# A change to a kernel

A Trainium2 kernel in raw Bass. Each change is traced through the code before it is run; then its result is given, and at the end why.

## The inputs

From the reference program:

~~~python
kernel_name = 'mk_sandwich_d2_jaxref_r8_4a3301'
~~~

The reference program's inputs, by name, type and shape:

~~~text
L0_attn_x: float32 [2, 1024, 128]
L0_attn_Wq: float32 [512, 128]
L0_attn_Wk: float32 [512, 128]
L0_attn_Wv: float32 [1024, 128]
L0_ffn_gate_w: float32 [8, 128]
L0_ffn_w1: float32 [8, 128, 128]
L0_ffn_b1: float32 [8, 128]
L0_ffn_w2: float32 [8, 128, 128]
L0_ffn_b2: float32 [8, 128]
L0_ffn_w3: float32 [8, 128, 128]
L0_ffn_b3: float32 [8, 128]
L0_ffn_sw1: float32 [256, 128]
L0_ffn_sw2: float32 [256, 128]
L0_ffn_sw3: float32 [128, 256]
L1_attn_Wq: float32 [128, 128]
L1_attn_bq: float32 [128]
L1_attn_Wk: float32 [128, 128]
L1_attn_bk: float32 [128]
L1_attn_Wv: float32 [128, 128]
L1_attn_bv: float32 [128]
L1_attn_Wo: float32 [128, 128]
L1_attn_bo: float32 [128]
L1_ffn_wqkv: float32 [2, 128, 1536]
L1_ffn_q_scale: float32 [2, 64]
L1_ffn_k_scale: float32 [2, 64]
L1_ffn_wo: float32 [2, 512, 128]
L1_ffn_ln_g: float32 [2, 128]
L1_ffn_ln_b: float32 [2, 128]
L1_ffn_w1: float32 [2, 128, 682]
L1_ffn_b1: float32 [2, 682]
L1_ffn_w2: float32 [2, 341, 128]
L1_ffn_b2: float32 [2, 128]
~~~

## The kernel

This version passes the check below. Parts that the changes do not touch are left out, as marked.

~~~python
from contextlib import ExitStack
import concourse.bass as bass
from concourse import mybir
F32 = mybir.dt.float32
BF16 = mybir.dt.bfloat16
U32 = mybir.dt.uint32
ALU = mybir.AluOpType
ACT = mybir.ActivationFunctionType
AX_X = mybir.AxisListType.X
P = 128
D = 128
BATCH, SEQ = 2, 1024
TOK = BATCH * SEQ
TILES = TOK // P
QT = SEQ // P
CH = 512
NCH = TOK // CH
# ... lines 18 to 20 left out
PAIRS = H0 // 2
E0, HE, I0 = 8, 128, 256
H1, HD1 = 16, 8
GROUPS = H1 // 4
STRIP = 32
DEPTH, H2, HD2, WIN = 2, 8, 64, 64
INNER = H2 * HD2
QK = 8.0
HID = int(D * 4 * 2 / 3)
ARENA = 15360
NPB = 4
class Chain:
    def __init__(self, eng, sem, base=0):
        self.eng, self.sem, self.base, self.n = eng, sem, base, 0
# ... lines 35 to 39 left out
    def step(self, ins):
        self.link(ins)
        self.settle()
def build(nc, a, out, UNTIL=4):
    with ExitStack() as ctx:
        def sb(name, shape, dt=F32):
            return ctx.enter_context(nc.sbuf_tensor(name, shape, dt))
        def sem(name):
            return ctx.enter_context(nc.semaphore(name))
        x_sb = sb("x_sb", [P, TILES, D])
        xn = sb("xn", [P, TILES, D])
        xT = sb("xT", [P, TOK])
        yT = sb("yT", [P, TOK])
        ident = sb("ident", [P, P])
# ... lines 54 to 58 left out
        ps = ctx.enter_context(nc.psum_tensor("ps", [P, 8, CH], F32))
        q_st = sb("q_st", [P, SEQ])
        k_st = sb("k_st", [P, SEQ])
        v_st = sb("v_st", [P, QT, 256])
        probs = sb("probs", [P, NPB, SEQ])
        probsT = sb("probsT", [P, 2, QT, CH])
        negmax = sb("negmax", [P, 2 * STRIP])
        rowsum = sb("rowsum", [P, 2 * STRIP])
        rrow = sb("rrow", [P, 2 * STRIP])
# ... lines 68 to 75 stand in the diff
        def carve(at, *shape):
            n = 1
            for x in shape:
                n *= x
            v = arena[:, at:at + n]
            if len(shape) > 1:
                names = "abcd"[:len(shape)]
                v = v.rearrange(f"p ({' '.join(names)}) -> p {' '.join(names)}",
                                **{c: x for c, x in zip(names[1:], shape[1:])})
            return v, at + n
        fnat, at = carve(0, 30, P)
        gnat = sb("gnat", [STRIP, P])
        fT, at = carve(at, E0 + 1, 3, P)
        swT, at = carve(at, 6, P)
# ... lines 90 to 92 left out
        sel_f, at = carve(at, E0, 2, P)
        sel_f = sel_f[0:STRIP]
        sel, at = carve(at, (E0 + 1) * P)
# ... lines 96 to 101 left out
        e_sel = work2[0:STRIP, 2304:2560].bitcast(BF16).rearrange("p (s n c) -> p s n c", s=2, n=2)
        ws = probsT[:, :, :, :].rearrange("p a k c -> p (a k) c")
        e_xs, e_mask, e_h, e_t3, e_t = (ws[:, 2 * i:2 * i + 2, :] for i in range(5))
        e_sg, e_sh = ws[:, 10:12, :], ws[:, 12:14, :]
        gw = probs[:, 0, :].rearrange("p (n t e) -> p n t e", t=TILES, e=E0)
# ... lines 107 to 127 stand in the diff
        M1 = [(0, P), (P, P), (2 * P, HID - 2 * P)]
        SUB = P // WIN
        w4qkv = work2[:, :].rearrange("p (l n) -> p l n", l=DEPTH)
        w4o = w0v[:, 0:4, :].rearrange("p s c -> p (s c)").rearrange("p (l n c) -> p l n c", l=DEPTH, c=P)
        b4 = sb("b4", [P, DEPTH, 9])
# ... lines 133 to 135 left out
        rot_c, at = carve(0, TILES, 2, HD2)
        rot_s, at = carve(at, TILES, 2, HD2)
        base_c, at = carve(at, QT, 2, HD2)
        base_s, at = carve(at, QT, 2, HD2)
        mask_f, at = carve(at, 2, P)
        hT, at = carve(at, WIN + TOK)
        l_qkv, at = carve(at, 3 * INNER)
        l_o, at = carve(at, 4, P)
        l_up, at = carve(at, 2 * HID)
        l_down, at = carve(at, 3, P)
        w4up, at = carve(at, DEPTH, 2 * HID)
        w4down, at = carve(at, DEPTH, 3, P)
        qk_scale, at = carve(at, DEPTH, 2, HD2)
        hq, at = carve(at, 2, P)
        hv, at = carve(at, 2, P + WIN)
# ... lines 151 to 174 left out
        s_ld_c = sem("s_ld_c")
        s_ld_z = sem("s_ld_z")
# ... lines 177 to 182 left out
        s_xT = sem("s_xT")
# ... lines 184 to 230 left out
        s_e_x3 = sem("s_e_x3")
        s_e_h = sem("s_e_h")
        s_e_t3 = sem("s_e_t3")
# ... lines 234 to 248 stand in the diff
        s_c_negmax = sem("s_c_negmax")
        s_c_exp = sem("s_c_exp")
        s_c_transA = sem("s_c_transA")
        s_c_transB = sem("s_c_transB")
        s_c_evA = sem("s_c_evA")
        s_c_evB = sem("s_c_evB")
        s_c_pv = sem("s_c_pv")
        s_c_o = sem("s_c_o")
        s_c_rr = sem("s_c_rr")
        s_c_rrp = sem("s_c_rrp")
        s_c_rT = sem("s_c_rT")
        s_c_bc = sem("s_c_bc")
        s_c_oT = sem("s_c_oT")
        s_c_bp = sem("s_c_bp")
        s_c_by = sem("s_c_by")
# ... lines 264 to 306 left out
        s_f_a = sem("s_f_a")
        s_f_ge = sem("s_f_ge")
        s_f_u = sem("s_f_u")
# ... lines 310 to 315 stand in the diff
            for b in range(BATCH):
                sp.dma_start(x_sb[:, b * QT:(b + 1) * QT, :],
                             a["L0_attn_x"][b].rearrange("(t p) d -> p t d", p=P)).then_inc(s_ld_x, 16)
            sp.dma_start(ident[:, :], a["c_ident"]).then_inc(s_ld_w0, 16)
            sp.dma_start(wnat[:, 0:4, :], a["L0_attn_Wq"].rearrange("(n p) d -> p n d", p=P)).then_inc(s_ld_w0, 16)
            sp.dma_start(wnat[:, 4:8, :], a["L0_attn_Wk"].rearrange("(n p) d -> p n d", p=P)).then_inc(s_ld_w0, 16)
            sp.dma_start(wnat[:, 8:16, :], a["L0_attn_Wv"].rearrange("(n p) d -> p n d", p=P)).then_inc(s_ld_w0, 16)
            for i, w in enumerate(("L0_ffn_w1", "L0_ffn_w2", "L0_ffn_w3")):
                sp.dma_start(fnat[:, 8 * i:8 * i + 8, :], a[w].rearrange("e h d -> h e d")).then_inc(s_ld_f, 16)
            sp.dma_start(fnat[:, 24:26, :], a["L0_ffn_sw1"].rearrange("(n p) d -> p n d", p=P)).then_inc(s_ld_f, 16)
            sp.dma_start(fnat[:, 26:28, :], a["L0_ffn_sw2"].rearrange("(n p) d -> p n d", p=P)).then_inc(s_ld_f, 16)
            sp.dma_start(fnat[:, 28:30, :], a["L0_ffn_sw3"].rearrange("d (n i) -> d n i", n=2)).then_inc(s_ld_f, 16)
            for i, w in enumerate(("L0_ffn_gate_w", "L0_ffn_b1", "L0_ffn_b2", "L0_ffn_b3")):
# ... lines 329 to 336 stand in the diff
            sp.dma_start(b3o[:, :], a["L1_attn_bo"].rearrange("(d o) -> d o", o=1)).then_inc(s_ld_c, 16)
            sp.wait_ge(s_ld_z, 1)
            for j in range(4):
# ... lines 340 to 352 stand in the diff
            sp.dma_start(mask_f, a["c_mask"]).then_inc(s_ld_r, 16)
            sp.dma_start(w4up[:, :, :], a["L1_ffn_w1"].rearrange("l d n -> d l n")).then_inc(s_ld_d, 16)
            for l in range(DEPTH):
                for m, (r, n) in enumerate(M1):
                    sp.dma_start(w4down[0:n, l, m, :], a["L1_ffn_w2"][l, r:r + n, :]).then_inc(s_ld_d, 16)
                    for part in range(2):
                        sp.dma_start(b4[0:n, l, 3 * part + m:3 * part + m + 1],
                                     a["L1_ffn_b1"][l, HID * part + r:HID * part + r + n]
                                     .rearrange("(d o) -> d o", o=1)).then_inc(s_ld_d, 16)
                for m, w in enumerate(("L1_ffn_b2", "L1_ffn_ln_g", "L1_ffn_ln_b")):
                    sp.dma_start(b4[:, l, 6 + m:7 + m], a[w][l].rearrange("(d o) -> d o", o=1)).then_inc(s_ld_d, 16)
                for m, w in enumerate(("L1_ffn_q_scale", "L1_ffn_k_scale")):
                    sp.dma_start(qk_scale[:, l, m, :], a[w][l].partition_broadcast(P)).then_inc(s_ld_d, 16)
            sp.wait_ge(s_res, UNTIL)
            for b in range(BATCH):
                sp.dma_start(out[b].rearrange("(t p) d -> p t d", p=P),
                             x_sb[:, b * QT:(b + 1) * QT, :]).then_inc(s_out, 16)
            sp.wait_ge(s_out, 16 * BATCH)
# ... lines 371 to 382 left out
        def _(pe):
# ... lines 384 to 423 left out
            def a_proj_v(b, m):
                pe.wait_ge(s_a_q, m)
                for half, done in ((0, s_a_projv0), (1, s_a_projv1)):
                    if half:
                        pe.wait_ge(s_a_k, m)
                    for i in range(4):
                        kt = 4 * half + i
# ... lines 431 to 439 left out
            with pe.Fori(0, PAIRS) as p:
                for b in range(BATCH):
                    n0 = 2 * NU * p + NU * b
                    m = 2 * p + b
                    def scores(u):
                        r, qt = R0 * (u // QT), u % QT
                        if u == 0:
                            pe.wait_ge(s_a_q, m + 1)
                            pe.wait_ge(s_a_k, m + 1)
                            pe.wait_ge(s_a_v0, m + 1)
                        elif u == 1:
                            pe.wait_ge(s_a_v1, m + 1)
                        else:
                            pe.wait_ge(s_a_exp, n0 + u - 1)
                        for n in range(2):
                            ins = pe.matmul(ps[:, 2 * (u % 2) + n, :], q_st[r:r + R0, qt * P:(qt + 1) * P],
                                            k_st[r:r + R0, n * CH:(n + 1) * CH], start=True, stop=True)
                        ins.then_inc(s_a_scores, 1)
# ... lines 458 to 572 left out
                    if k >= 1:
                        down(k - 1)
                down(2 * NCH - 1)
# ... lines 576 to 629 stand in the diff
                        pe.wait_ge(s_c_evA, n0 + u + 1)
                        for kt in range(min(4, qt + 1)):
                            ins = pe.transpose(ps[:, 4, kt * P:(kt + 1) * P],
# ... lines 633 to 692 stand in the diff
            with pe.Fori(0, DEPTH) as l:
                T0 = TILES * l
                def proj_qk(t, par):
# ... lines 696 to 704 left out
                def step(t, par):
# ... lines 706 to 817 left out
        def _(dve):
            ch = Chain(dve, s_dve)
# ... lines 820 to 835 left out
            def norm_out(k):
# ... lines 837 to 841 left out
                for t in range(TILES):
                    ch.link(dve.tensor_scalar(xn[:, t, :], ps[:, t // 4, (t % 4) * P:(t % 4 + 1) * P],
                                              mv[:, t, 0:1], rstd[:, t:t + 1], ALU.subtract, ALU.mult))
# ... lines 845 to 854 stand in the diff
            dve.sem_inc(s_a_oadd, 1)
            dve.wait_ge(s_ld_x, 16 * BATCH)
            norm_in(0)
            for g, dst in enumerate((w0q[:, 0:4, :], w0k[:, 0:4, :], w0v[:, 0:2, :], w0v[:, 2:4, :])):
                dve.wait_ge(s_w0p, g + 1)
                ch.link(dve.tensor_copy(dst, ps[:, 4 + g, :].rearrange("p (n c) -> p n c", n=dst.shape[1])))
            ch.settle()
# ... lines 862 to 884 left out
            dve.memset(yT[:, :], 0.0).then_inc(s_a_ozero, 1)
            def a_evac_k(m):
                dve.wait_ge(s_a_projk, m)
                dve.tensor_copy(k_st[:, :].rearrange("p (n c) -> p n c", n=2), ps[:, 2:4, :]).then_inc(s_a_k, 1)
# ... lines 889 to 895 left out
            with dve.Fori(0, PAIRS) as p:
                for b in range(BATCH):
# ... lines 898 to 904 left out
                    def rrecip(u):
                        dve.wait_ge(s_a_exp, n0 + u + 1)
                        dve.reciprocal(rrow[:, u:u + 1], rowsum[:, u:u + 1]).then_inc(s_a_rrow, 1)
# ... lines 908 to 966 left out
            dve.sem_inc(s_G, 1)
# ... lines 968 to 977 left out
            with dve.Fori(0, E0 // 2) as i:
# ... lines 979 to 987 left out
                for k in range(2 * NCH):
# ... lines 989 to 999 left out
                    dve.scalar_tensor_tensor(out=e_t[:, k % 2, :], in0=ps[:, 7, :], scalar=e_b[:, s, 1:2],
                                             in1=e_t3[:, k % 2, :], op0=ALU.add, op1=ALU.mult)\
# ... lines 1002 to 1004 left out
                    if k == NCH + 1:
                        e_weights(0, 2 * i + 2, s_e_wA)
            norm_out(1)
# ... lines 1008 to 1031 stand in the diff
                        dve.wait_ge(s_c_scores, n0 + u + 1)
                        if u >= 2:
                            dve.wait_ge(s_c_exp, n0 + u - 1)
                        dve.sem_inc(s_c_go, 1)
                        s2 = ps[:, 2 * (u % 2):2 * (u % 2) + 2, :].rearrange("p n c -> p (n c)")[:, 0:w]
                        dve.tensor_tensor_reduce(c_sb[:, u % 2, 0:w], s2, c_T[:, j, SEQ - w:SEQ], 1.0, -3.0e38,
                                                 ALU.add, ALU.max, cmax[:, u:u + 1]).then_inc(s_c_bias, 1)
                        dve.wait_ge(s_c_bias, n0 + u + 1)
                        dve.tensor_scalar(negmax[:, u:u + 1], cmax[:, u:u + 1], -1.0, None, ALU.mult)\
                           .then_inc(s_c_negmax, 1)
                    def copy_out(u):
                        j, qt = u % 4, u // 4
                        if qt >= 4:
                            dve.wait_ge(s_c_transB, h0 + u - CU // 2 + 1)
                            dve.tensor_copy(c_pT[:, qt % 2, j, 4:qt + 1, :],
                                            ps[:, 5, 0:(qt - 3) * P].rearrange("p (k c) -> p k c", c=P))\
                               .then_inc(s_c_evB, 1)
                    for u in range(CU):
# ... lines 1050 to 1063 stand in the diff
            ch.link(dve.tensor_copy(ident_b[:, :], ident[:, :]))
            ch.link(dve.memset(hT[:, :], 0.0))
            ch.link(dve.memset(d_kT[:, :, :, :], 0.0))
            dve.wait_ge(s_ld_r, 16 * 3)
            ch.link(dve.tensor_copy(mask_b, mask_f[:, 1:2, :].to_broadcast([P, TILES, P])))
            ch.settle()
# ... lines 1070 to 1073 left out
            dve.wait_ge(s_xT, NCH * 4)
            dve.sem_inc(s_d_init, 1)
            PER_LAYER = 42
            with dve.Fori(0, DEPTH) as l:
# ... lines 1078 to 1102 left out
                dve.sem_inc(s_d_wst, 1)
# ... lines 1104 to 1130 left out
                def step(t, par):
                    n = T0 + t
                    if exists(t, 2):
                        rotate(t + 2, par)
                    if exists(t, -1):
                        dve.wait_ge(s_d_pt, n)
                        dve.tensor_copy(d_pT[:, :, :].rearrange("p h c -> p (h c)"),
                                        ps[:, 4:6, :].rearrange("p n c -> p (n c)")).then_inc(s_d_pT, 1)
                    if exists(t, 0):
                        dve.wait_ge(s_d_s, n + 1)
                        dve.tensor_reduce(d_nm[:, par, :], ps[:, 6:8, :].rearrange("p n (h c) -> p (n h) c", c=P),
                                          AX_X, ALU.max).then_inc(s_d_nm, 1)
                        dve.wait_ge(s_d_nm, n + 1)
                        dve.tensor_scalar(d_nm8[:, par, :], d_nm[:, par, :], -QK, None, ALU.mult)\
                           .then_inc(s_d_nm8, 1)
                    if exists(t, -2):
                        dve.wait_ge(s_d_w, n - 1)
                        z = xT[:, bass.ds((t - 2) * P, P)]
                        dve.tensor_tensor(z, ps[:, 3, 0:P], z, ALU.add).then_inc(s_d_z, 1)
                    if exists(t, 3):
                        copy_hq(t + 3, 1 - par)
                    if exists(t, 1):
                        copy_hv(t + 1, 1 - par)
                    if exists(t, 0):
                        dve.wait_ge(s_d_e, n + 1)
                        dve.reciprocal(d_rr[:, par, :], d_sum[:, par, :]).then_inc(s_d_rr, 1)
# ... lines 1157 to 1202 left out
        def _(act):
# ... lines 1204 to 1223 left out
            with act.Fori(0, PAIRS) as p:
                for b in range(BATCH):
                    n0 = 2 * NU * p + NU * b
                    m = 2 * p + b
                    def soft(u):
                        act.wait_ge(s_a_negmax, n0 + u + 1)
                        if u >= NPB:
                            act.wait_ge(s_a_trans, 2 * (n0 + u - NPB) + 2)
                        s2 = ps[:, 2 * (u % 2):2 * (u % 2) + 2, :].rearrange("p n c -> p (n c)")
                        act.activation(probs[:, u % NPB, :], s2, ACT.Exp, bias=negmax[:, u:u + 1],
                                       accum_out=rowsum[:, u:u + 1]).then_inc(s_a_exp, 1)
# ... lines 1235 to 1250 left out
            act.activation(gw[:, 1], gw[:, 0], ACT.Exp).then_inc(s_gexp, 1)
            for k in range(2 * NCH):
# ... lines 1253 to 1258 left out
                if k >= 3 and k % 2 == 1:
                    c = k // 2 - 1
                    act.wait_ge(s_sh_z, c + 1)
                    act.copy(yT[:, c * CH:(c + 1) * CH], ps[:, 4 + c % 2, :]).then_inc(s_sh_y, 1)
            act.wait_ge(s_sh_z, NCH)
            act.copy(yT[:, (NCH - 1) * CH:NCH * CH], ps[:, 4 + (NCH - 1) % 2, :]).then_inc(s_sh_y, 1)
            for g in range(NCH):
                act.wait_ge(s_gTp, g + 1)
                act.copy(gT[:, g * CH:(g + 1) * CH], ps[0:STRIP, 6 + g % 2, :]).then_inc(s_gT, 1)
            with act.Fori(0, E0 // 2) as i:
                n0 = 2 * NCH * i
                def mask(k):
# ... lines 1271 to 1273 left out
                    act.copy(e_mask[:, k % 2, :], ps[:, 2, :]).then_inc(s_e_mask, 1)
                mask(0)
                for k in range(2 * NCH):
# ... lines 1277 to 1279 left out
                    act.activation(e_h[:, k % 2, :], ps[:, 3 + k % 2, :], ACT.Silu,
                                   bias=e_b[:, k // NCH, 0:1]).then_inc(s_e_h, 1)
            norm_out(1)
# ... lines 1283 to 1299 stand in the diff
                    m = 2 * g + b
                    h0 = CU // 2 * m
                    def soft(u):
                        qt = u // 4
                        w = (qt + 1) * P
                        act.wait_ge(s_c_negmax, n0 + u + 1)
                        if u >= NPB:
                            v = u - NPB
                            if v // 4 >= 4:
# ... lines 1309 to 1316 stand in the diff
                        act.wait_ge(s_c_transA, n0 + u + 1)
# ... lines 1318 to 1340 stand in the diff
                               bias=bias_y[:, 0:1]).then_inc(s_c_yc, 1)
            act.wait_ge(s_c_yc, NCH)
            act.sem_inc(s_y[2], 1)
            norm_out(2)
            norm_in(3)
            with act.Fori(0, DEPTH) as l:
# ... lines 1347 to 1351 left out
                def step(t, par):
                    n = T0 + t
                    if exists(t, 0):
                        act.wait_ge(s_d_qkt, n + 1)
                        act.copy(d_qT, ps[:, 4, :].rearrange("p (m c) -> p m c", m=4)).then_inc(s_d_qT, 1)
                        act.copy(d_kT[:, par, :, :], ps[:, 5, :].rearrange("p (m c) -> p m c", m=4))\
                           .then_inc(s_d_kT, 1)
                    if exists(t, 2):
                        square(t + 2, par)
                    if exists(t, 0):
                        act.wait_ge(s_d_vp, n + 1)
                        act.copy(d_va[:, par, :], ps[:, 2, :])
                        act.copy(d_vs[:, par, :], ps[:, 3, :]).then_inc(s_d_v, 1)
                        act.wait_ge(s_d_nm8, n + 1)
                        for h in range(H2):
                            ins = act.activation(d_p[:, par, h, :], ps[:, 6 + h // 4, (h % 4) * P:(h % 4 + 1) * P],
                                                 ACT.Exp, bias=d_nm8[:, par, h:h + 1], scale=QK,
                                                 accum_out=d_sum[:, par, h:h + 1])
                        ins.then_inc(s_d_e, 1)
                    if exists(t, -1):
                        act.wait_ge(s_d_o, n)
                        act.copy(d_o[:, 1 - par, :, :], ps[:, 2, :].rearrange("p (m c) -> p m c", m=4))\
                           .then_inc(s_d_oT, 1)
# ... lines 1375 to 1378 left out
                act.activation(sd[:, :], mv[:, :, 1], ACT.Sqrt, bias=eps_c[:, 0:1]).then_inc(s_f_sd, 1)
                for g in range(NCH):
                    act.wait_ge(s_f_xp, NCH * l + g + 1)
                    act.activation(yT[:, g * CH:(g + 1) * CH], ps[:, 4 + g, :], ACT.Identity,
                                   bias=l_b[:, 8:9], scale=l_b[:, 7:8]).then_inc(s_f_yT, 1)
                for c in range(NCH):
                    for m, (r, n) in enumerate(M1):
# ... lines 1386 to 1389 left out
                        act.activation(gbuf[0:n, c % 2, m, :], ps[0:n, m, :], ACT.Gelu,
                                       bias=l_b[0:n, 3 + m:4 + m]).then_inc(s_f_ge, 1)
            norm_out(3)
        @block.gpsimd
        def _(pool):
# ... lines 1395 to 1405 left out
            pool.sem_inc(s_e_y, 2)
            pool.wait_ge(s_sh_y, NCH)
            with pool.Fori(0, E0 // 2) as i:
                for k in range(2 * NCH):
                    c = k % NCH
                    y = yT[:, c * CH:(c + 1) * CH]
                    pool.wait_ge(s_e_t, 2 * NCH * i + k + 1)
                    pool.wait_ge(s_e_y, 2 * NCH * i + k + 2)
# ... lines 1414 to 1433 stand in the diff
                def unit_norm(t, par):
                    n = T0 + t
                    kq = d_kq[par]
                    pool.wait_ge(s_d_m, n + 1)
                    pool.tensor_tensor(kq, d_mA[:, par, :], d_mB[:, par, :], ALU.add).then_inc(s_d_add, 1)
# ... lines 1439 to 1445 left out
                def step(t, par):
                    if exists(t, 2):
                        unit_norm(t + 2, par)
                    if exists(t, 0):
                        v = d_p[:, par, :, :]
                        pool.wait_ge(s_d_rr, T0 + t + 1)
                        pool.tensor_tensor(v, v, d_rr[:, par, :].unsqueeze(2).to_broadcast([P, H2, P]), ALU.mult)\
                            .then_inc(s_d_p, 1)
# ... lines 1454 to 1456 left out
def _constants():
    import numpy as np
    f = np.float32
    c = {"c_ident": np.eye(128, dtype=f)}
    e, part, r = np.meshgrid(np.arange(E0), np.arange(2), np.arange(STRIP), indexing="ij")
    pick = np.where(part == 0, (r < 24) & (r % 8 == e), r == 24 + e).astype(f)
    c["c_sel"] = np.ascontiguousarray(np.broadcast_to(pick.transpose(2, 0, 1)[..., None], (STRIP, E0, 2, P)))
    c["c_iota8"] = np.ascontiguousarray(np.broadcast_to(np.arange(E0, dtype=f), (P, TILES, E0)))
# ... lines 1465 to 1471 stand in the diff
    pos = np.arange(SEQ, dtype=f)
    angle = pos[:, None] * (f(1.0) / np.power(f(10000.0), half / f(HD2)))[None, :]
    base = (half + f(0.4 * HD2)) / f(1.4 * HD2)
    scale = np.power(base[None, :], ((pos - SEQ // 2) / f(WIN // 2))[:, None])
    cos, sin = np.cos(angle), np.sin(angle)
    both = lambda u, v: np.concatenate([u, v], axis=1)
# ... lines 1478 to 1484 left out
_INS = [
# ... lines 1486 to 1496 left out
    "L0_ffn_b1",
    "L0_ffn_b2",
    "L0_ffn_b3",
# ... lines 1500 to 1510 stand in the diff
    "L1_ffn_w2",
    "L1_ffn_b1",
    "L1_ffn_b2",
# ... lines 1514 to 1532 left out
~~~

## The check

Each version is built for the chip and then run in the instruction-level simulator with its race detector on. The run must end, and the outputs must be finite and agree with the reference within bounds. A version can fail by a data race, a semaphore race, a deadlock, NaN or inf, wrong values, a read of memory that it has not written, or a refusal by the build. The simulator fills memory that was never written with NaN and refuses most reads of bytes that still belong to an earlier tile. The race detector takes semaphore waits and drains, with what follows from them, as order. Queue order serves between TensorE's matmuls and transposes, except in the row-tile case below; on another engine it does not order a compute instruction's write after an earlier compute instruction's read, whatever the distance. It also counts as data races, when nothing orders them, two engines on one PSUM bank and 32-partition quadrant, reads included; two matmuls from different row tiles of one tiling mode into one bank and quadrant; and two Pool instructions in which different Q7 cores both read or both write the same 16 partitions, the cores being counted from each operand's start partition. A wait on an engine's compute instruction covers its earlier compute instructions. Most reads of SBUF or PSUM bytes last written under another tensor's name are refused, padding included.

## Change 1, to the kernel above

~~~diff
--- before.py
+++ after.py
@@ -68,8 +68,8 @@
         wq_st = sb("wq_st", [P, P])
         wk_st = sb("wk_st", [P, P])
         wv_st = sb("wv_st", [P, 256])
-        w0q = sb("w0q", [P, PAIRS + 1, P])
-        w0k = sb("w0k", [P, PAIRS + 1, P])
+        w0qk = sb("w0qk", [P, 2, PAIRS + 1, P])
+        w0q, w0k = w0qk[:, 0, :, :], w0qk[:, 1, :, :]
         w0v = sb("w0v", [P, PAIRS + 1, 256])
         wnat = probsT[:, 0, :, :].rearrange("p k (n c) -> p (k n) c", c=P)[:, 0:16, :]
         arena = sb("arena", [P, ARENA])
@@ -107,21 +107,27 @@
         gmax = sb("gmax", [P, TILES])
         gsum = sb("gsum", [P, TILES])
         top_i = sb("top_i", [P, TILES, E0], U32)
-        nat3 = sb("nat3", [P, 3, P])
-        w3 = sb("w3", [P, GROUPS + 1, 3, P])
+        nat3 = sb("nat3", [P, 4, P])
+        b3n = sb("b3n", [P, 3])
         w3o = sb("w3o", [P, GROUPS, P])
-        b3 = sb("b3", [P, GROUPS + 1, 3])
         b3o = sb("b3o", [P, 1])
-        c_w = sb("c_w", [P, 3, P])
-        c_b = sb("c_b", [P, 3])
         bias_y = sb("bias_y", [P, 1])
-        slopes = sb("slopes", [P, H1])
+        slopes = sb("slopes", [P, H1 + 4])
         rel = sb("rel", [P, SEQ])
         sel_q = sb("sel_q", [STRIP, QT, P])
+        v_nat = sb("v_nat", [P, TILES, P])
+        scr = nc.dram_tensor("c_parts", (2, 3, BATCH, P, SEQ), BF16, kind="Internal").ap()
+        c_qs = [q_st[:, :].bitcast(BF16).rearrange("p (c n) -> p c n", c=2),
+                yT[:, 0:SEQ].bitcast(BF16).rearrange("p (c n) -> p c n", c=2)]
+        c_ks = [k_st[:, :].bitcast(BF16).rearrange("p (c n) -> p c n", c=2),
+                yT[:, SEQ:TOK].bitcast(BF16).rearrange("p (c n) -> p c n", c=2)]
+        c_v = v_st[:, :, :].rearrange("p a b -> p (a b)").rearrange("p (b k c) -> p b k c", b=2, k=QT)
         c_sb, at = carve(0, 2, SEQ)
         c_T, at = carve(at, 4, SEQ)
-        oT, at = carve(at, GROUPS, TOK)
-        c_o, at = carve(at, 1, SEQ)
+        c_part = arena[:, ARENA - 6 * SEQ:ARENA].bitcast(BF16).rearrange("p (w b n c) -> p w b n c", w=2, b=2, n=3)
+        oT1, at = carve(at, GROUPS + 1, SEQ)
+        oT0, at = carve(at, GROUPS, SEQ)
+        c_o = w0qk[:, :, :, :].rearrange("p a b c -> p (a b c)")[:, 0:SEQ]
         c_rT = sb("c_rT", [STRIP, P])
         cmax = sb("cmax", [P, STRIP])
         c_pT = probsT[:, :, :, :].rearrange("p a k c -> p a (k c)").rearrange("p a (j k q) -> p a j k q", j=4, k=QT)
@@ -234,15 +240,19 @@
         s_e_x2 = sem("s_e_x2")
         s_e_t = sem("s_e_t")
         s_e_y = sem("s_e_y")
-        s_c_wst = sem("s_c_wst")
-        s_c_pad = sem("s_c_pad")
         s_c_go = sem("s_c_go")
-        s_c_projq = sem("s_c_projq")
-        s_c_projk = sem("s_c_projk")
+        s_c_proj = sem("s_c_proj")
+        s_c_qe = sem("s_c_qe")
+        s_c_ke = sem("s_c_ke")
+        s_c_kr = sem("s_c_kr")
+        s_c_pq = sem("s_c_pq")
+        s_c_pk = sem("s_c_pk")
+        s_c_scr = sem("s_c_scr")
+        s_c_st = [sem(f"s_c_st{b}") for b in range(BATCH)]
         s_c_projv = sem("s_c_projv")
-        s_c_q = sem("s_c_q")
-        s_c_k = sem("s_c_k")
         s_c_v = sem("s_c_v")
+        s_c_vz = sem("s_c_vz")
+        s_c_vst = sem("s_c_vst")
         s_c_T = sem("s_c_T")
         s_c_scores = sem("s_c_scores")
         s_c_bias = sem("s_c_bias")
@@ -310,6 +320,8 @@
         s_f_y = sem("s_f_y")
         s_f_z = sem("s_f_z")
         s_d_init = sem("s_d_init")
+        STACK = 16 * 24
+        CU = 4 * QT
         block = ctx.enter_context(nc.Block())
         @block.sync
         def _(sp):
@@ -329,8 +341,10 @@
                 sp.dma_start(gnat[8 * i:8 * i + 8, :], a[w]).then_inc(s_ld_f, 16)
             sp.dma_start(sel_f[:, :, :, :], a["c_sel"]).then_inc(s_ld_f, 16)
             sp.dma_start(iota8[:, :, :], a["c_iota8"]).then_inc(s_ld_f, 16)
-            for i, w in enumerate(("L1_attn_Wq", "L1_attn_Wk", "L1_attn_Wv")):
+            for i, w in enumerate(("L1_attn_Wq", "L1_attn_Wk", "L1_attn_Wv", "L1_attn_Wo")):
                 sp.dma_start(nat3[:, i, :], a[w]).then_inc(s_ld_c, 16)
+            for i, w in enumerate(("L1_attn_bq", "L1_attn_bk", "L1_attn_bv")):
+                sp.dma_start(b3n[:, i:i + 1], a[w].rearrange("(d o) -> d o", o=1)).then_inc(s_ld_c, 16)
             sp.dma_start(slopes[:, :], a["c_slopes"]).then_inc(s_ld_c, 16)
             sp.dma_start(rel[:, :], a["c_rel"]).then_inc(s_ld_c, 16)
             sp.dma_start(sel_q[:, :, :], a["c_selq"]).then_inc(s_ld_c, 16)
@@ -340,13 +354,33 @@
                 r = STRIP * j
                 sp.dma_start(w3o[r:r + HD1, :, :],
                              a["L1_attn_Wo"].rearrange("(g j e) o -> j e g o", j=4, e=HD1)[j]).then_inc(s_ld_c, 16)
-                for i, w in enumerate(("L1_attn_bq", "L1_attn_bk", "L1_attn_bv")):
-                    sp.dma_start(b3[r:r + HD1, 0:GROUPS, i],
-                                 a[w].rearrange("(g j e) -> j e g", j=4, e=HD1)[j],
-                                 allow_slow_non_contiguous=True).then_inc(s_ld_c, 16)
             sp.wait_ge(s_y[1], 1)
             sp.dma_start(w4qkv[:, :, :], a["L1_ffn_wqkv"].rearrange("l d n -> d l n")).then_inc(s_ld_d, 16)
             sp.dma_start(w4o, a["L1_ffn_wo"].rearrange("l (n p) d -> p l n d", p=P)).then_inc(s_ld_d, 16)
+            def c_stack(g, b):
+                for j in range(4):
+                    head = bass.ds((4 * g + j) * HD1, HD1)
+                    for part, times in enumerate((3, 3, 2)):
+                        r = 64 * (j % 2) + 24 * part
+                        sp.dma_start(c_qs[b][r:r + HD1 * times, j // 2, :],
+                                     scr[0, part, b, head, :].unsqueeze(0).to_broadcast([times, HD1, SEQ]))\
+                          .then_inc(s_c_st[b], 16)
+                        sp.dma_start(c_ks[b][r:r + HD1 * times, j // 2, :], scr[1, 0:times, b, head, :])\
+                          .then_inc(s_c_st[b], 16)
+            for b in range(BATCH):
+                for w, whole in ((0, s_c_pq), (1, s_c_pk)):
+                    sp.wait_ge(whole, b + 1)
+                    sp.dma_start(scr[w, :, b, :, :].rearrange("n p c -> p n c"), c_part[:, w, b, :, :])\
+                      .then_inc(s_c_scr, 16)
+                sp.wait_ge(s_c_scr, 32 * (b + 1))
+                c_stack(0, b)
+            with sp.Fori(0, GROUPS - 1) as g:
+                for b in range(BATCH):
+                    sp.wait_ge(s_c_scores, 8 * QT * g + 4 * QT * (b + 1))
+                    sp.sem_inc(s_c_go, 1)
+                    c_stack(g + 1, b)
+            sp.wait_ge(s_c_scores, 2 * CU * (GROUPS - 1) + 1)
+            sp.sem_inc(s_c_st[0], STACK)
             sp.wait_ge(s_y[2], 1)
             sp.dma_start(base_c, a["c_rotc"].rearrange("(t p) n d -> p t n d", p=P)).then_inc(s_ld_r, 16)
             sp.dma_start(base_s, a["c_rots"].rearrange("(t p) n d -> p t n d", p=P)).then_inc(s_ld_r, 16)
@@ -576,54 +610,57 @@
             pe.wait_ge(s_y[1], 1)
             norm_out(1)
             norm_in(2)
-            def c_proj_q(b):
-                for n in range(2):
-                    ins = pe.matmul(ps[:, n, :], c_w[:, 0, :], xT[:, b * SEQ + n * CH:b * SEQ + (n + 1) * CH],
+            pe.wait_ge(s_xT, NCH * 3)
+            pe.wait_ge(s_ld_c, 16 * 15)
+            pe.matmul(ps[:, 4, 0:1], nat3[:, 3, :], b3n[:, 2:3], start=True, stop=True).then_inc(s_c_bp, 1)
+            for b in range(BATCH):
+                if b == 1:
+                    pe.wait_ge(s_c_by, 1)
+                for w in range(2):
+                    for n in range(2):
+                        ins = pe.matmul(ps[:, 4 * b + 2 * w + n, :], nat3[:, w, :],
+                                        xT[:, b * SEQ + n * CH:b * SEQ + (n + 1) * CH], start=True, stop=True)
+                    ins.then_inc(s_c_proj, 1)
+            pe.wait_ge(s_c_qe, 1)
+            pe.wait_ge(s_c_ke, 1)
+            for t in range(TILES):
+                ins = pe.matmul(ps[:, t // 4, (t % 4) * P:(t % 4 + 1) * P], xT[:, t * P:(t + 1) * P],
+                                nat3[:, 2, :], start=True, stop=True)
+            ins.then_inc(s_c_projv, 1)
+            pe.wait_ge(s_c_qe, 2)
+            pe.wait_ge(s_c_ke, 4)
+            pe.wait_ge(s_c_v, 1)
+            def c_scores(b, u):
+                r, c, qt = 64 * (u % 2), u % 4 // 2, u // 4
+                w = (qt + 1) * P
+                for n in range((w + CH - 1) // CH):
+                    e = min(w, (n + 1) * CH)
+                    ins = pe.matmul(ps[:, 2 * (u % 2) + n, 0:e - n * CH],
+                                    c_qs[b][r:r + 64, c, qt * P:(qt + 1) * P],
+                                    c_ks[b][r:r + 64, c, n * CH:e], start=True, stop=True)
+                ins.then_inc(s_c_scores, 1)
+            def c_turn_sums(f, b, h0):
+                pe.wait_ge(s_c_rr, f + 1)
+                pe.wait_ge(s_c_evB, h0 + 1)
+                pe.transpose(ps[0:STRIP, 5, 0:P], rrow[:, CU * (1 - b):CU * (2 - b)], ident[:, :])\
+                  .then_inc(s_c_rrp, 1)
+            def c_spread(f, half):
+                if half == 0:
+                    pe.wait_ge(s_c_rT, f + 1)
+                else:
+                    pe.wait_ge(s_c_oT, 2 * f + 1)
+                for i in range(4):
+                    ins = pe.matmul(ps[:, 5, i * P:(i + 1) * P], sel_q[:, 4 * half + i, :], c_rT[:, :],
                                     start=True, stop=True)
-                ins.then_inc(s_c_projq, 1)
-            def c_proj_k(b):
-                for n in range(2):
-                    ins = pe.matmul(ps[:, 2 + n, :], c_w[:, 1, :], xT[:, b * SEQ + n * CH:b * SEQ + (n + 1) * CH],
-                                    start=True, stop=True)
-                ins.then_inc(s_c_projk, 1)
-            def c_proj_v(b, m):
-                pe.wait_ge(s_c_q, m)
-                for kt in range(QT):
-                    t = b * QT + kt
-                    ins = pe.matmul(ps[:, kt // 4, (kt % 4) * P:(kt % 4 + 1) * P], xT[:, t * P:(t + 1) * P],
-                                    c_w[:, 2, :], start=True, stop=True)
-                ins.then_inc(s_c_projv, 1)
-            pe.wait_ge(s_xT, NCH * 3)
-            pe.wait_ge(s_c_wst, 1)
-            pe.wait_ge(s_ld_c, 16 * 23)
-            for g in range(GROUPS):
-                ins = pe.matmul(ps[:, 4, 0:1], w3o[:, g, :], b3[:, g, 2:3], start=(g == 0), stop=(g == GROUPS - 1))
-            ins.then_inc(s_c_bp, 1)
-            c_proj_q(0)
-            c_proj_k(0)
-            c_proj_v(0, 1)
-            pe.wait_ge(s_c_by, 1)
-            CU = 4 * QT
+                ins.then_inc(s_c_bc, 1)
+            pe.wait_ge(s_c_st[0], STACK)
+            c_scores(0, 0)
+            c_scores(0, 1)
             with pe.Fori(0, GROUPS) as g:
                 for b in range(BATCH):
                     n0 = 2 * CU * g + CU * b
                     m = 2 * g + b
                     h0 = CU // 2 * m
-                    def scores(u):
-                        r, qt = STRIP * (u % 4), u // 4
-                        if u == 0:
-                            pe.wait_ge(s_c_q, m + 1)
-                            pe.wait_ge(s_c_v, m + 1)
-                            pe.wait_ge(s_c_k, m + 1)
-                        if u >= 2:
-                            pe.wait_ge(s_c_bias, n0 + u - 1)
-                        w = (qt + 1) * P
-                        for n in range((w + CH - 1) // CH):
-                            e = min(w, (n + 1) * CH)
-                            ins = pe.matmul(ps[:, 2 * (u % 2) + n, 0:e - n * CH],
-                                            q_st[r:r + STRIP, qt * P:(qt + 1) * P],
-                                            k_st[r:r + STRIP, n * CH:e], start=True, stop=True)
-                        ins.then_inc(s_c_scores, 1)
                     def turn(u):
                         qt = u // 4
                         pe.wait_ge(s_c_exp, n0 + u + 1)
@@ -633,60 +670,63 @@
                                                probs[:, u % NPB, kt * P:(kt + 1) * P], ident[:, :])
                         ins.then_inc(s_c_transA, 1)
                         if qt >= 4:
+                            if u == CU // 2:
+                                pe.wait_ge(s_c_oT, 2 * m + 2)
                             pe.wait_ge(s_c_evB, h0 + u - CU // 2 + 1)
                             for kt in range(4, qt + 1):
                                 ins = pe.transpose(ps[:, 5, (kt - 4) * P:(kt - 3) * P],
                                                    probs[:, u % NPB, kt * P:(kt + 1) * P], ident[:, :])
                             ins.then_inc(s_c_transB, 1)
                     def weigh(qt):
+                        if qt == 0:
+                            pe.wait_ge(s_c_vst, m + 1)
                         pe.wait_ge(s_c_evA, n0 + 4 * qt + 5)
                         if qt >= 4:
                             pe.wait_ge(s_c_evB, h0 + 4 * (qt - 4) + 5)
                         pe.wait_ge(s_c_o, QT * m + qt + 1)
-                        if qt < 2:
-                            pe.wait_ge(s_c_oT, m + 1)
                         for kt in range(qt + 1):
                             for j in range(4):
                                 ins = pe.matmul(ps[STRIP * j:STRIP * j + STRIP, 6 + qt % 2, 0:P],
-                                                v_st[:, kt, STRIP * j:STRIP * j + STRIP],
+                                                c_v[:, b, kt, STRIP * j:STRIP * j + STRIP],
                                                 c_pT[:, qt % 2, j, kt, :], start=(kt == 0), stop=(kt == qt),
                                                 tile_position=(0, STRIP * j))
                         ins.then_inc(s_c_pv, 1)
                     for u in range(CU):
-                        scores(u)
+                        if u >= 2:
+                            pe.wait_ge(s_c_bias, n0 + u - 1)
+                            c_scores(b, u)
                         if u >= 3:
                             turn(u - 3)
+                        if u == 2:
+                            c_turn_sums(m, b, h0)
+                        if u == 4:
+                            c_spread(m, 0)
+                        if u == 6:
+                            c_spread(m, 1)
                         if u >= 7 and u % 4 == 3:
                             weigh((u - 7) // 4)
-                    if b == 1:
-                        pe.wait_ge(s_c_wst, g + 2)
+                    pe.wait_ge(s_c_st[1 - b], STACK * (g + 1 + b))
                     pe.wait_ge(s_c_bias, n0 + CU - 1)
-                    c_proj_q(1 - b)
+                    c_scores(1 - b, 0)
                     turn(CU - 3)
                     turn(CU - 2)
                     pe.wait_ge(s_c_bias, n0 + CU)
-                    c_proj_k(1 - b)
+                    c_scores(1 - b, 1)
                     turn(CU - 1)
                     weigh(QT - 1)
-                    pe.wait_ge(s_c_rr, m + 1)
-                    pe.wait_ge(s_c_evA, n0 + CU + 1)
-                    pe.transpose(ps[0:STRIP, 4, 0:P], rrow[:, 0:CU], ident[:, :]).then_inc(s_c_rrp, 1)
-                    c_proj_v(1 - b, m + 2)
-                    pe.wait_ge(s_c_rT, m + 1)
-                    pe.wait_ge(s_c_o, QT * (m + 1) + 2)
-                    for qt in range(QT):
-                        ins = pe.matmul(ps[:, 6 + qt // 4, (qt % 4) * P:(qt % 4 + 1) * P], sel_q[:, qt, :],
-                                        c_rT[:, :], start=True, stop=True)
-                    ins.then_inc(s_c_bc, 1)
-            pe.wait_ge(s_c_oT, 2 * GROUPS + 1)
+            m = 2 * GROUPS
+            c_turn_sums(m, 0, CU // 2 * m)
+            c_spread(m, 0)
+            c_spread(m, 1)
+            pe.wait_ge(s_c_oT, 4 * GROUPS + 2)
+            pe.wait_ge(s_c_o, QT * m + 2)
             for c in range(NCH):
                 for g in range(GROUPS):
-                    ins = pe.matmul(ps[:, 4 + c, :], w3o[:, g, :], oT[:, g, c * CH:(c + 1) * CH],
+                    o = (oT0[:, g, :], oT1[:, g + 1, :])[c // 2]
+                    ins = pe.matmul(ps[:, 4 + c, :], w3o[:, g, :], o[:, (c % 2) * CH:(c % 2 + 1) * CH],
                                     start=(g == 0), stop=(g == GROUPS - 1))
                 ins.then_inc(s_c_y, 1)
             pe.wait_ge(s_c_yc, NCH)
-            pe.wait_ge(s_c_v, 2 * GROUPS + 1)
-            pe.wait_ge(s_c_k, 2 * GROUPS + 1)
             norm_out(2)
             norm_in(3)
             pe.wait_ge(s_d_init, 1)
@@ -845,10 +885,8 @@
                 ch.settle()
                 dve.tensor_tensor(x_sb[:, :, :], x_sb[:, :, :], xn[:, :, :], ALU.add).then_inc(s_res, 1)
                 dve.wait_ge(s_res, k + 1)
-            dve.memset(w3[:, :, :, :], 0.0)
             dve.memset(w3o[:, :, :], 0.0)
-            dve.memset(b4[:, :, :], 0.0)
-            dve.memset(b3[:, :, :], 0.0).then_inc(s_ld_z, 1)
+            dve.memset(b4[:, :, :], 0.0).then_inc(s_ld_z, 1)
             dve.sem_inc(s_c_evB, 1)
             dve.memset(eps_c[:, :], EPS).then_inc(s_eps, 1)
             dve.sem_inc(s_a_evB, 1)
@@ -1008,24 +1046,40 @@
             norm_in(2)
             dve.wait_ge(s_c_bp, 1)
             dve.tensor_tensor(bias_y[:, :], ps[:, 4, 0:1], b3o[:, :], ALU.add).then_inc(s_c_by, 1)
-            def c_evac_q(m):
-                dve.wait_ge(s_c_projq, m)
-                dve.tensor_scalar(q_st[:, :].rearrange("p (n c) -> p n c", n=2), ps[:, 0:2, :], c_b[:, 0:1],
-                                  HD1 ** -0.5, ALU.add, ALU.mult).then_inc(s_c_q, 1)
-            c_evac_q(1)
-            CU = 4 * QT
-            dve.sem_inc(s_c_T, 1)
+            def c_tables(g):
+                for j in range(4):
+                    ins = dve.tensor_scalar(c_T[:, j, :], rel[:, :], slopes[:, bass.ds(4 * g + j, 1)], None, ALU.mult)
+                ins.then_inc(s_c_T, 1)
+            def c_recip(b):
+                dve.reciprocal(rrow[:, CU * (1 - b):CU * (2 - b)], rowsum[:, CU * (1 - b):CU * (2 - b)])\
+                   .then_inc(s_c_rr, 1)
+            def c_divide(f, b, g, half):
+                n = slice(half * CH, (half + 1) * CH)
+                o = oT0[:, g, n] if b else oT1[:, g, n]
+                dve.wait_ge(s_c_o, QT * f + 2)
+                dve.wait_ge(s_c_bc, 2 * f + half + 1)
+                dve.tensor_tensor(o, ps[:, 5, :], c_o[:, n], ALU.mult).then_inc(s_c_oT, 1)
+            for b in range(BATCH):
+                q = probs[:, 2 * b, :]
+                dve.wait_ge(s_c_proj, 2 * b + 1)
+                dve.tensor_scalar(q.rearrange("p (n c) -> p n c", n=2), ps[:, 4 * b:4 * b + 2, :], b3n[:, 0:1],
+                                  HD1 ** -0.5, ALU.add, ALU.mult).then_inc(s_c_qe, 1)
+                dve.wait_ge(s_c_qe, b + 1)
+                ch.step(dve.tensor_copy(c_part[:, 0, b, 0, :], q))
+                ch.step(dve.tensor_tensor(q, q, c_part[:, 0, b, 0, :], ALU.subtract))
+                ch.step(dve.tensor_copy(c_part[:, 0, b, 1, :], q))
+                dve.tensor_tensor(c_part[:, 0, b, 2, :], q, c_part[:, 0, b, 1, :], ALU.subtract).then_inc(s_c_pq, 1)
+                if b == 0:
+                    c_tables(0)
+            dve.memset(c_o, 0.0)
+            ch.step(dve.memset(rowsum[:, :], 1.0))
             with dve.Fori(0, GROUPS) as g:
                 for b in range(BATCH):
                     n0 = 2 * CU * g + CU * b
                     m = 2 * g + b
                     h0 = CU // 2 * m
                     if b == 0:
-                        for j in range(4):
-                            ins = dve.tensor_scalar(c_T[:, j, :], rel[:, :], slopes[:, bass.ds(4 * g + j, 1)], None,
-                                                    ALU.mult)
-                        ins.then_inc(s_c_T, 1)
-                        dve.wait_ge(s_c_T, g + 2)
+                        dve.wait_ge(s_c_T, g + 1)
                     def bias(u):
                         j, qt = u % 4, u // 4
                         w = (qt + 1) * P
@@ -1050,14 +1104,21 @@
                         bias(u)
                         if u >= 3:
                             copy_out(u - 3)
-                    c_evac_q(m + 2)
+                        if u == 1:
+                            dve.wait_ge(s_c_exp, n0 + 1)
+                            c_recip(b)
+                        if u == 5:
+                            c_divide(m, b, g, 0)
+                        if u == 7:
+                            c_divide(m, b, g, 1)
                     for u in range(CU - 3, CU):
                         copy_out(u)
-                    dve.wait_ge(s_c_exp, n0 + CU)
-                    dve.reciprocal(rrow[:, 0:CU], rowsum[:, 0:CU]).then_inc(s_c_rr, 1)
-                    dve.wait_ge(s_c_bc, m + 1)
-                    dve.tensor_tensor(oT[:, g, b * SEQ:(b + 1) * SEQ], ps[:, 6:8, :].rearrange("p n c -> p (n c)"),
-                                      c_o[:, 0, :], ALU.mult).then_inc(s_c_oT, 1)
+                    if b == 1:
+                        c_tables(g + 1)
+            dve.wait_ge(s_c_exp, 2 * GROUPS * CU)
+            c_recip(0)
+            c_divide(2 * GROUPS, 0, GROUPS, 0)
+            c_divide(2 * GROUPS, 0, GROUPS, 1)
             norm_out(2)
             norm_in(3)
             ch.link(dve.memset(half_c[:, :], -0.5))
@@ -1283,17 +1344,26 @@
             norm_in(2)
             act.sem_inc(s_c_evA, 1)
             act.sem_inc(s_c_o, 2)
-            def c_evac_k(m):
-                act.wait_ge(s_c_projk, m)
-                act.activation(k_st[:, :].rearrange("p (n c) -> p n c", n=2), ps[:, 2:4, :], ACT.Identity,
-                               bias=c_b[:, 1:2]).then_inc(s_c_k, 1)
-            def c_evac_v(m):
-                act.wait_ge(s_c_projv, m)
-                act.copy(v_st[:, :, 0:P].rearrange("p (n k) c -> p n k c", n=2),
-                         ps[:, 0:2, :].rearrange("p n (k c) -> p n k c", k=4)).then_inc(s_c_v, 1)
-            c_evac_k(1)
-            c_evac_v(1)
-            CU = 4 * QT
+            def c_key(b, part):
+                k = probs[:, 2 * b + 1, :]
+                if part == 0:
+                    act.wait_ge(s_c_proj, 2 * b + 2)
+                    act.activation(k.rearrange("p (n c) -> p n c", n=2), ps[:, 4 * b + 2:4 * b + 4, :], ACT.Identity,
+                                   bias=b3n[:, 1:2]).then_inc(s_c_ke, 1)
+                    act.wait_ge(s_c_ke, 3 * b + 1)
+                else:
+                    act.wait_ge(s_c_kr, 2 * b + 1)
+                act.copy(c_part[:, 1, b, part, :], k).then_inc(s_c_ke, 1)
+            def c_keep_sums(f):
+                act.wait_ge(s_c_rrp, f + 1)
+                act.copy(c_rT[:, :], ps[0:STRIP, 5, 0:P]).then_inc(s_c_rT, 1)
+            c_key(0, 0)
+            c_key(0, 1)
+            c_key(1, 0)
+            act.wait_ge(s_c_projv, 1)
+            act.copy(v_nat[:, :, :].rearrange("p (n k) c -> p n (k c)", n=4), ps[:, 0:4, :]).then_inc(s_c_v, 1)
+            c_key(1, 1)
+            act.wait_ge(s_c_kr, 4)
             with act.Fori(0, GROUPS) as g:
                 for b in range(BATCH):
                     n0 = 2 * CU * g + CU * b
@@ -1309,8 +1379,8 @@
                                 act.wait_ge(s_c_transB, h0 + v - CU // 2 + 1)
                             else:
                                 act.wait_ge(s_c_transA, n0 + v + 1)
-                        act.activation(probs[:, u % NPB, 0:w], c_sb[:, u % 2, 0:w], ACT.Exp,
-                                       bias=negmax[:, u:u + 1], accum_out=rowsum[:, u:u + 1]).then_inc(s_c_exp, 1)
+                        act.activation(probs[:, u % NPB, 0:w], c_sb[:, u % 2, 0:w], ACT.Exp, bias=negmax[:, u:u + 1],
+                                       accum_out=rowsum[:, CU * b + u:CU * b + u + 1]).then_inc(s_c_exp, 1)
                     def copy_out(u):
                         j, qt = u % 4, u // 4
                         k = min(4, qt + 1)
@@ -1318,23 +1388,24 @@
                         act.copy(c_pT[:, qt % 2, j, 0:k, :],
                                  ps[:, 4, 0:k * P].rearrange("p (k c) -> p k c", c=P)).then_inc(s_c_evA, 1)
                     def out_tile(qt):
+                        if qt == 0:
+                            act.wait_ge(s_c_oT, 2 * m + 2)
                         act.wait_ge(s_c_pv, QT * m + qt + 1)
-                        act.copy(c_o[:, 0, qt * P:(qt + 1) * P], ps[:, 6 + qt % 2, 0:P]).then_inc(s_c_o, 1)
+                        act.copy(c_o[:, qt * P:(qt + 1) * P], ps[:, 6 + qt % 2, 0:P]).then_inc(s_c_o, 1)
                     for u in range(CU):
                         if u >= 3:
                             copy_out(u - 3)
                         if u >= 8 and u % 4 == 0:
                             out_tile((u - 8) // 4)
                         soft(u)
+                        if u == 3:
+                            c_keep_sums(m)
                     copy_out(CU - 3)
                     copy_out(CU - 2)
-                    c_evac_k(m + 2)
                     copy_out(CU - 1)
                     out_tile(QT - 2)
                     out_tile(QT - 1)
-                    act.wait_ge(s_c_rrp, m + 1)
-                    act.copy(c_rT[:, :], ps[0:STRIP, 4, 0:P]).then_inc(s_c_rT, 1)
-                    c_evac_v(m + 2)
+            c_keep_sums(2 * GROUPS)
             for c in range(NCH):
                 act.wait_ge(s_c_y, c + 1)
                 act.activation(yT[:, c * CH:(c + 1) * CH], ps[:, 4 + c, :], ACT.Identity,
@@ -1414,20 +1485,28 @@
                     pool.tensor_tensor(y, y, e_t[:, k % 2, :], ALU.add).then_inc(s_e_y, 1)
             pool.wait_ge(s_e_y, E0 * NCH + 2)
             pool.sem_inc(s_y[1], 1)
-            pool.sem_inc(s_c_oT, 1)
-            pool.wait_ge(s_ld_c, 16 * 23)
-            for i in range(3):
-                ins = pool.tensor_copy(w3[:, 0:GROUPS, i, :].rearrange("p g (j e) -> p g j e", e=STRIP)[:, :, :, 0:HD1],
-                                       nat3[:, i, :].rearrange("p (g j e) -> p g j e", j=4, e=HD1))
-            ins.then_inc(s_c_pad, 1)
-            pool.wait_ge(s_c_pad, 1)
-            def c_weights(g):
-                pool.tensor_copy(c_w[:, :, :], w3[:, g, :, :])
-                pool.tensor_copy(c_b[:, :], b3[:, g, :]).then_inc(s_c_wst, 1)
-            c_weights(0)
-            with pool.Fori(0, GROUPS) as g:
-                pool.wait_ge(s_c_scores, 8 * QT * g + 4 * QT + 1)
-                c_weights(g + 1)
+            pool.memset(v_st[:, :, :], 0.0).then_inc(s_c_vz, 1)
+            for b in range(BATCH):
+                k = probs[:, 2 * b + 1, :]
+                pool.wait_ge(s_c_ke, 3 * b + 2)
+                pool.tensor_tensor(k, k, c_part[:, 1, b, 0, :], ALU.subtract).then_inc(s_c_kr, 1)
+                pool.wait_ge(s_c_ke, 3 * b + 3)
+                pool.wait_ge(s_c_kr, 2 * b + 1)
+                pool.tensor_tensor(c_part[:, 1, b, 2, :], k, c_part[:, 1, b, 1, :], ALU.subtract).then_inc(s_c_kr, 1)
+                pool.wait_ge(s_c_kr, 2 * b + 2)
+                pool.sem_inc(s_c_pk, 1)
+            def c_values(g, b):
+                pool.tensor_copy(c_v[:, b, :, :].rearrange("p k (j e) -> p k j e", j=4)[:, :, :, 0:HD1],
+                                 v_nat[:, b * QT:(b + 1) * QT, bass.ds(4 * HD1 * g, 4 * HD1)]
+                                 .rearrange("p k (j e) -> p k j e", j=4)).then_inc(s_c_vst, 1)
+            pool.wait_ge(s_c_v, 1)
+            pool.wait_ge(s_c_vz, 1)
+            c_values(0, 0)
+            c_values(0, 1)
+            with pool.Fori(0, GROUPS - 1) as g:
+                for b in range(BATCH):
+                    pool.wait_ge(s_c_pv, 2 * QT * g + QT * (b + 1))
+                    c_values(g + 1, b)
             pool.wait_ge(s_d_init, 1)
             with pool.Fori(0, DEPTH) as l:
                 T0 = TILES * l
@@ -1465,7 +1544,7 @@
     p, k = np.arange(P)[:, None], np.arange(SEQ)[None, :] - (SEQ - P)
     c["c_rel"] = np.where(k <= p, k - p, -1e32).astype(f)
     c["c_slopes"] = np.ascontiguousarray(np.broadcast_to(
-        np.power(f(2.0 ** (-8.0 / H1)), np.arange(1, H1 + 1, dtype=f)), (P, H1))).astype(f)
+        np.power(f(2.0 ** (-8.0 / H1)), np.arange(1, H1 + 5, dtype=f)), (P, H1 + 4))).astype(f)
     r, q, s = np.meshgrid(np.arange(STRIP), np.arange(QT), np.arange(P), indexing="ij")
     c["c_selq"] = ((r // 4 == q) & (r % 4 == s // STRIP)).astype(f)
     half = np.arange(0, HD2, 2, dtype=f)
@@ -1500,11 +1579,11 @@
     "L1_attn_Wq",
     "L1_attn_Wk",
     "L1_attn_Wv",
-    "L1_attn_bo",
     "L1_attn_Wo",
     "L1_attn_bq",
     "L1_attn_bk",
     "L1_attn_bv",
+    "L1_attn_bo",
     "L1_ffn_wqkv",
     "L1_ffn_wo",
     "L1_ffn_w1",
~~~

### Trace

Step 1, the hunks.
- Tensors: `w0qk` replaces `w0q`/`w0k`; `w3`, `b3`, `c_w`, `c_b` go; `b3n`, `v_nat`, DRAM `scr` arrive; `nat3` and `slopes` widen; `c_part`, `oT1`, `oT0` are carved and `c_o` moves into `w0qk`.
- Semaphores: six go, eleven come; `STACK`=384, `CU`=32.
- sp: new loads, `scr` writes, `c_stack`, one final `sem_inc`.
- PE: one projection for all heads, 64-row bf16 scores, row sums and spread in bank 5, delayed by one turn.
- DVE: split of q, `c_tables`, `c_recip`, `c_divide`. ACT: `c_key`, `c_keep_sums`. Pool: split of k, `c_values`.
- Constants: 20 slopes; `_INS` moves `L1_attn_bo`.

Step 2, space and aliasing. SBUF per partition: +8192 (`v_nat`), +512, +12, +16, against -7680, -60, -1536, -12: it shrinks. Arena: `c_sb` 0..2048, `c_T` ..6144, `oT1` ..11264, `oT0` ..15360, exactly ARENA. `c_part` is 9216..15360, 12288 bf16 = 2*2*3*1024. Does a divide overwrite `c_part` before the DMA reads it? `oT1[0]` at 6144 is outside. The first `oT0` write is m=1, and PE reaches m=1 only past `s_c_st[1]`>=384, whose DMAs follow `sp.wait_ge(s_c_scr, 64)`. That orders it. `w0q[:, 0:4, :]` implies PAIRS 4, so `w0qk` holds 1280 floats, enough for 1024.

Step 3, loads. `s_ld_c`: 4+3+3+1+4=15, matching `16 * 15`. `s_ld_z` is raised by the `b4` memset, after the `w3o` memset. The output bias is Wo^T bv through `nat3[:, 3, :]` and `b3n[:, 2:3]`, equal to the old sum over groups.

Step 4, projection and PSUM. `s_xT` 12 frees the banks. b=0 uses banks 0-3, b=1 banks 4-7 after `s_c_by` has released bank 4. The V matmuls reuse 0-3 after `s_c_qe` 1 and `s_c_ke` 1. Scores wait for `s_c_qe` 2, `s_c_ke` 4 (the b=1 activation) and `s_c_v` 1. No bank is shared.

Step 5, splits. `s_c_ke` runs 1,2 (key 0,0), 3 (key 0,1), 4,5 (key 1,0), 6. Pool waits 2,3 then 5,6. `s_c_kr` runs 1..4; ACT waits 1, 3 and 4. A circle? ACT key(1,1) needs kr 3, which needs ke 5, already raised before; `s_c_projv` needs only ke 1 and qe 1. None. In-place subtraction of k follows ke 2 and 5, when the rounding copy has finished reading. q is stepped by `ch.step`, whose `settle` closes each link. ACT waits kr 4 before `soft` rewrites `probs`; DVE's own reads precede `s_c_negmax`.

Step 6, the stack. Are 64 rows all written? Parts start at 24*part with 24, 24, 16 rows: 0..64. q is repeated and k parts run 0:3, 0:3, 0:2, so products pair properly. j%2 and j//2 match u%2 and u%4//2. DMAs: 4*3*2=24, so STACK agrees. The destination is [24, SEQ] and the source [3, 8, SEQ]: counts and order agree; whether the builder accepts differing ranks the Trainium skill does not say. It stays a small risk.

Step 7, stack semaphores. PE waits st[1]>=384(g+1) at b=0 and st[0]>=384(g+2) at b=1. sp refills b after `s_c_scores` 64g+32(b+1), the last score of that batch. Last trip g=3, b=1 wants st[0]>=1920: 1 + 3 stacks, then the `sem_inc` of 384. Could that increment meet the wait for 1536? It follows score 193, which PE issues after that wait. No race. `s_c_go` has two incrementing engines but no wait on it is printed.

Step 8, row tiles. Different row tiles may not write one bank and quadrant together (the Trainium skill, "PSUM — Partial Sum Buffer"). Even u uses r=0 and banks 0-1, odd u uses r=64 and banks 2-3, always. The pre-issued pair keeps that parity and waits for `s_c_bias` n0+31 and n0+32.

Step 9, bank 5 in trip m. u=2: transpose after `s_c_evB` 16m+1 (1 initial + 16m), so earlier evacuations are done. u=4: spread after `s_c_rT` m+1. u=6: second half after `s_c_oT` 2m+1. u=16: `turn` waits `s_c_oT` 2m+2. Banks 6 and 7 no longer hold the spread, so the removed `s_c_oT` wait in `weigh` is not missed.

Step 10, deadlock by hand, u=0..8. DVE u=1 needs exp n0+1: ACT has it. PE u=2 needs rr m+1: raised at DVE u=1. PE u=4 needs rT: ACT after `soft(3)`, which needs score 4, issued at PE u=3. DVE u=5 needs score 6, from PE u=5, and bc 2m+1, from PE u=4. PE u=6 needs oT 2m+1. ACT u=8 `out_tile(0)` needs oT 2m+2 from DVE u=7, whose spread was PE u=6. It progresses.

Step 11, the removed `dve.wait_ge(s_c_exp, n0 + CU)`. Does `bias(0)` of the next trip overwrite `c_sb[:, 0]` while exp 30 reads it? `copy_out(31)` waits for transB of u=31, and `turn(31)` waited exp n0+32. Covered. The removed ACT wait on rrp: probs slot 3 is read by transB(31), but `out_tile(7)` waits for pv, issued later on PE.

Step 12, row sums. `rowsum` halves alternate; `c_recip(b)` reads half 1-b, complete at exp n0+1. The next write of that half follows a later `s_c_negmax`, which covers the reciprocal. Trip 0 reads 1.0 and the zeroed `c_o`, so `oT1[0]` is zero. The result of (g,0) goes to `oT0[g]`, of (g,1) to `oT1[g+1]`; the final matmuls read just these.

Step 13, `c_T` and values. `bias` waits on `s_c_bias` after each read, so `c_tables(g+1)` cannot overtake one; g+1=4 reads slopes 16..19 of 20. Its last write precedes the final divides, hence `s_y[2]` and the rotary DMAs. `c_values` refills b after `s_c_pv` 16g+8(b+1); vst m+1 matches 2 initial plus refills. The padding was zeroed under `v_st`.

Step 14, the tail. rr 9, evB 129, rT 9, bc 17/18, oT 18, o 66: each is raised exactly. Bank 4 is free by evA n0+33 in `weigh(7)`. ACT rewrites yT after PE read it. The removed `s_c_v`/`s_c_k` waits guarded banks no longer refilled for evacuation.

Step 15, `_INS`. The lines that use the list are left out; lookups shown go by name (`a["..."]`), so reordering shows no fault.

Step 16, forecast. No fault is found. The riskiest new access is the DMA refill of `c_qs`/`c_ks` under running scores, closed by `sp.wait_ge(s_c_scores, ...)` and the `s_c_st` waits. Left are the rank-mismatched DMA and the unseen use of `_INS`. A pass is expected.

Verdict before the run: it passes the check (chance of passing: 82 in 100).

### Result

The version passed the check.

## Why change 1 passed

A near version failed with a data race:

~~~text
RaceCondition: Single-core race (core 0)
WRITE(arena) without proper synchronization with prior op READ(arena) that updates s_c_scr to 64, but this WRITE only waited on s_c_scr >= 32. The prior op is SDMA packets on HWDGE queue of SP (qSPDynamicHW) engines 0,1,2,3,4,5,6,7,8,9,10,11,12,13,14,15 (#62 on engine 0).
Prior Instruction I-121 :  SP DMACopy wait:S[s_c_pk]>=2 out=[dt.bfloat16@c_parts_set+917504:[[1024, 128], [262144, 3], [1, 1024]]] in=[dt.bfloat16@arena_set+21504:[[30720, 128], [1024, 3], [1, 1024]]] queue=qSPDynamicHW mode=Copy oob_is_err=True cce_op=AluOpType.bypass single_packet=False ant_dge_precooked=True  update:S[s_c_scr]+=16
[cut]
~~~

From that version to this one:

~~~diff
--- before.py
+++ after.py
@@ -125,7 +125,7 @@
         c_sb, at = carve(0, 2, SEQ)
         c_T, at = carve(at, 4, SEQ)
-        c_part = arena[:, at:at + 6 * SEQ].bitcast(BF16).rearrange("p (w b n c) -> p w b n c", w=2, b=2, n=3)
+        c_part = arena[:, ARENA - 6 * SEQ:ARENA].bitcast(BF16).rearrange("p (w b n c) -> p w b n c", w=2, b=2, n=3)
+        oT1, at = carve(at, GROUPS + 1, SEQ)
         oT0, at = carve(at, GROUPS, SEQ)
-        oT1, at = carve(at, GROUPS + 1, SEQ)
         c_o = w0qk[:, :, :, :].rearrange("p a b c -> p (a b c)")[:, 0:SEQ]
         c_rT = sb("c_rT", [STRIP, P])
@@ -380,4 +380,5 @@
                     sp.sem_inc(s_c_go, 1)
                     c_stack(g + 1, b)
+            sp.wait_ge(s_c_scores, 2 * CU * (GROUPS - 1) + 1)
             sp.sem_inc(s_c_st[0], STACK)
             sp.wait_ge(s_y[2], 1)
~~~

The easiest place to break is the reuse of arena space: `c_divide` writes `oT1` and `oT0` over `c_part`, which SP's DMAs still read into `scr`.

The message's read starts at bf16 element 21504, float 10752: in the near layout (`c_part` from 6144) this is the w=1, b=1 part, floats 10752 to 12288. There `oT1` began at 10240. The write is cut off, but is likely `c_divide(0, 0, 0, 1)` in trip m=0, floats 10752 to 11264. PE had passed only `pe.wait_ge(s_c_st[0], STACK)`, whose stack follows `s_c_scr` 32, while that read raises it to 64.

The rule, from the message and the check: a compute engine's write must be ordered behind the completion of the DMA that reads those bytes.

Now `c_part` fills 9216 to 15360 and `oT1[0]` is 6144 to 7168. The first overlapping write is `oT0[0]`, 11264 to 12288, in trip m=1. Its spread follows `pe.wait_ge(s_c_st[1 - b], STACK * (g + 1 + b))` with b=0, whose DMAs follow `s_c_scr` 64.

The other differing line holds the last `s_c_st[0]` increment behind score 193, issued after PE's wait for 1536. Its absence alone: not run.

On a chip. No chip run of this version is shown, and a pass in the simulator leaves that open.

The trace in hindsight. The forecast was right. Step 2 decided it, with the carve offsets and the chain from trip m=1 back to `s_c_scr` 64; step 7 closed the semaphore increment, and score 193 recounts as 2 + 5*32 + 30 + 1. Step 2 names only `oT0`; `oT1[3]` and `oT1[4]` also overlap `c_part`, but are first written at m=6 and in the tail. Step 15 rested on left-out uses of `_INS`, step 5 on the unprinted `settle`, and step 2 inferred PAIRS from a slice. The pass settles, for builder and simulator, the doubt of step 6 about [24, SEQ] against [3, 8, SEQ] and that of step 15 about the order of `_INS`.

To carry over. When scratch that several DMAs read is overlaid with later results, compute each part's range and check that the first overlapping write follows the completion count of the DMA reading that part, not just an earlier count on the same semaphore.
